# A change to a kernel

A Trainium2 kernel in Tile. Each change is traced through the code before it is run; then its result is given, and at the end why.

## The inputs

From the reference program:

~~~python
kernel_name = 'mk_sandwich_d1_jaxref_r4_4ece8e'
~~~

The reference program's inputs, by name, type and shape:

~~~text
L0_attn_x: float32 [16, 512, 256]
L0_attn_in_proj_w: float32 [1288, 256]
L0_attn_conv_w: float32 [768, 4]
L0_attn_conv_b: float32 [768]
L0_attn_dt_bias: float32 [8]
L0_attn_A_log: float32 [8]
L0_attn_D: float32 [8]
L0_attn_norm_w: float32 [512]
L0_attn_out_proj_w: float32 [256, 512]
L0_ffn_W1: float32 [1024, 256]
L0_ffn_b1: float32 [1024]
L0_ffn_W2: float32 [256, 1024]
L0_ffn_b2: float32 [256]
~~~

## The kernel

This version passes the check below.

~~~python
from contextlib import ExitStack
import concourse.bass as bass
import concourse.tile as tile
from concourse import mybir
from concourse.masks import make_identity
from concourse._compat import with_exitstack
F32 = mybir.dt.float32
BF16 = mybir.dt.bfloat16
AF = mybir.ActivationFunctionType
ALU = mybir.AluOpType
AX = mybir.AxisListType
PSUM = bass.MemoryType.PSUM
P = 128
L = 512
NC = L // P
DM = 256
DI = 512
NST = 128
NH = 8
HD = 64
CONV = DI + 2 * NST
NCV = CONV // P
DPROJ = 2 * DI + 2 * NST + NH
NJ = DI // P
FF = 1024
NF = FF // P
EPS = 1e-5
ATANH = [1.0 / k for k in (17, 15, 13, 11, 9, 7, 5, 3)]
@with_exitstack
def mamba_ffn_kernel(
    ctx: ExitStack,
    tc: tile.TileContext,
    x: bass.AP,
    w_in: bass.AP,
    conv_w: bass.AP,
    conv_b: bass.AP,
    dt_bias: bass.AP,
    a_log: bass.AP,
    d_skip: bass.AP,
    norm_w: bass.AP,
    w_out: bass.AP,
    w1: bass.AP,
    b1: bass.AP,
    w2: bass.AP,
    b2: bass.AP,
    out: bass.AP,
):
    nc = tc.nc
    NB = x.shape[0]
    const = ctx.enter_context(tc.tile_pool(name="const", bufs=1))
    io = ctx.enter_context(tc.tile_pool(name="io", bufs=3))
    sa = ctx.enter_context(tc.tile_pool(name="sa", bufs=2))
    three = ctx.enter_context(tc.tile_pool(name="three", bufs=3))
    one = ctx.enter_context(tc.tile_pool(name="one", bufs=1))
    big = ctx.enter_context(tc.tile_pool(name="big", bufs=4))
    sb = ctx.enter_context(tc.tile_pool(name="sb", bufs=2))
    small = ctx.enter_context(tc.tile_pool(name="small", bufs=3))
    dram = ctx.enter_context(tc.tile_pool(name="dram", bufs=2, space=bass.MemoryType.DRAM))
    ps_a = ctx.enter_context(tc.tile_pool(name="ps_a", bufs=4, space=PSUM))
    ps_tr = ctx.enter_context(tc.tile_pool(name="ps_tr", bufs=2, space=PSUM))
    ps_c = ctx.enter_context(tc.tile_pool(name="ps_c", bufs=2, space=PSUM))
    xin = {}
    def load_x(b):
        xt = io.tile([P, NC, DM], F32, tag="xin", name=f"xin_{b}")
        nc.sync.dma_start(xt, x[b].rearrange("(c p) d -> p c d", p=P))
        xin[b] = xt
    load_x(0)
    ident = const.tile([P, P], F32)
    make_identity(nc, ident)
    ones = const.tile([P, P], F32)
    nc.gpsimd.memset(ones, 1.0)
    incl = const.tile([P, P], F32)
    nc.gpsimd.affine_select(
        out=incl, in_=ones, compare_op=ALU.is_ge, fill=0.0, base=0,
        pattern=[[1, P]], channel_multiplier=-1,
    )
    after = const.tile([P, P], F32)
    nc.gpsimd.affine_select(
        out=after, in_=ones, compare_op=ALU.is_gt, fill=0.0, base=0,
        pattern=[[-1, P]], channel_multiplier=1,
    )
    rhs_e = const.tile([P, NC, NH, P], BF16)
    lhs_e = const.tile([P, NC, P], BF16)
    def exponent_constants():
        nc.gpsimd.affine_select(
            out=rhs_e[:, 0], in_=rhs_e[:, 0], compare_op=ALU.is_ge, fill=-1e30, base=126,
            pattern=[[0, NH], [1, P]], channel_multiplier=-2,
        )
        yield 1.0
        for j in range(3):
            nc.gpsimd.affine_select(
                out=rhs_e[:, 0], in_=rhs_e[:, 0], compare_op=ALU.not_equal, fill=-1.0, base=-j,
                pattern=[[-3, NH], [0, P]], channel_multiplier=1,
            )
            yield 1.0
        for j in range(2):
            nc.gpsimd.affine_select(
                out=lhs_e, in_=lhs_e, compare_op=ALU.not_equal, fill=1.0, base=126 - j,
                pattern=[[0, NC], [1, P]], channel_multiplier=-2,
            )
            yield 1.0
        nc.gpsimd.memset(lhs_e[0:27], 1.0)
        for c in range(1, NC):
            nc.scalar.copy(rhs_e[:, c], rhs_e[:, 0])
            yield 1.0
    mhalf = const.tile([P, NC], F32)
    nc.gpsimd.memset(mhalf, -0.5)
    win_sb = const.tile([P, 2, DI + CONV], F32)
    win_v = w_in.rearrange("(k p) n -> p k n", p=P)
    nc.sync.dma_start(win_sb[:, :, DI:], win_v[:, :, DI : DI + CONV])
    cw_sb = const.tile([P, NCV, 4], F32)
    nc.scalar.dma_start(cw_sb, conv_w)
    cb_sb = const.tile([P, NCV], F32)
    nc.scalar.dma_start(cb_sb, conv_b)
    nc.sync.dma_start(win_sb[:, :, 0:DI], win_v[:, :, 0:DI])
    wdt_sb = const.tile([P, 2, 32], F32)
    nc.gpsimd.memset(wdt_sb, 0.0)
    nc.sync.dma_start(wdt_sb[:, :, 0:NH], win_v[:, :, DI + CONV :])
    dtb = const.tile([P, 1], F32)
    nc.gpsimd.memset(dtb, 0.0)
    for b in range(1, min(3, NB)):
        load_x(b)
    alog = const.tile([P, NH], F32)
    nc.scalar.dma_start(alog, a_log.partition_broadcast(P))
    dsk = const.tile([P, NJ], F32)
    for q in range(2):
        nc.scalar.dma_start(
            dsk[q * HD : (q + 1) * HD, :],
            d_skip.rearrange("(j q) -> q j", q=2)[q].partition_broadcast(HD),
        )
    nw_sb = const.tile([P, DI // P], F32)
    nc.scalar.dma_start(nw_sb, norm_w)
    b1_sb = const.tile([P, NF], F32)
    nc.scalar.dma_start(b1_sb, b1)
    b2_sb = const.tile([P, DM], F32)
    nc.scalar.dma_start(b2_sb, b2.partition_broadcast(P))
    wo_sb = const.tile([P, DI // P, DM], F32)
    nc.sync.dma_start(wo_sb, w_out.rearrange("(k p) n -> p k n", p=P))
    w1_in = one.tile([P, NF, L], F32, tag="hT", name="w1_in")
    w1_sb = w1_in[:, 0 : 2 * FF // L, :].rearrange("p f t -> p (f t)").rearrange(
        "p (k n) -> p k n", k=2
    )
    nc.sync.dma_start(w1_sb, w1.rearrange("(k p) n -> p k n", p=P))
    w1_bf = const.tile([P, 2, FF], BF16)
    w2_sb = const.tile([P, NF, DM], F32)
    nc.sync.dma_start(w2_sb, w2.rearrange("(k p) n -> p k n", p=P))
    for c in range(NC):
        nc.sync.dma_start(dtb[32 * c : 32 * c + NH, :], dt_bias.rearrange("(h o) -> h o", o=1))
    negA = const.tile([P, NH], F32)
    nc.scalar.activation(negA, alog, AF.Exp)
    nc.vector.tensor_scalar_mul(negA, negA, -1.0)
    x3p_0 = one.tile([P, 3, 2, L], BF16, tag="x3p", name="low_2")
    ternaries = {
        1: (w1_sb, w1_in[:, 4:8, :].rearrange("p f t -> p (f t)"), w1_bf),
        2: (w2_sb, x3p_0.rearrange("p j k t -> p (j k t)")[:, 0 : 4 * L], w2_sb),
    }
    halves = {}
    def scales():
        for k in range(DI // P):
            nc.scalar.activation(
                wo_sb[:, k, :], wo_sb[:, k, :], AF.Copy, scale=nw_sb[:, k : k + 1]
            )
        for n, (w, low, _) in ternaries.items():
            part = small.tile([P, 1], F32, tag="tpart", name=f"tpart_{n}")
            nc.vector.tensor_reduce(part, w, AX.XY, ALU.add, apply_absolute_value=True)
            yield 2.0
            tot = ps_tr.tile([P, 512], F32, tag="tr", name=f"ttot_{n}")
            nc.tensor.matmul(tot[:, 0:1], ones, part, start=True, stop=True)
            half = const.tile([P, 1], F32, name=f"thalf_{n}")
            nc.vector.tensor_scalar(half, tot[:, 0:1], 1.0 / (DM * FF), 1e-8, ALU.mult, ALU.max)
            nc.vector.tensor_scalar_mul(half, half, 0.5)
            nhalf = const.tile([P, 1], F32, name=f"tnhalf_{n}")
            nc.vector.tensor_scalar_mul(nhalf, half, -1.0)
            flat = w.rearrange("p k n -> p (k n)")
            for j in range(4):
                at = slice(j * 512, (j + 1) * 512)
                nc.gpsimd.tensor_scalar(low[:, at], flat[:, at], nhalf, None, ALU.is_lt)
            halves[n] = half
            yield 1.0
    def ternary(n):
        w, low, dst = ternaries[n]
        flat, to = w.rearrange("p k n -> p (k n)"), dst.rearrange("p k n -> p (k n)")
        for j in range(4):
            at = slice(j * 512, (j + 1) * 512)
            nc.vector.scalar_tensor_tensor(
                to[:, at], flat[:, at], halves[n], low[:, at], ALU.is_gt, ALU.subtract
            )
            yield 1.0
    class Norm:
        def __init__(self, src, name):
            self.src = src
            self.st = small.tile([P, NC, 6], F32, tag="st", name=f"st_{name}")
            self.mv = small.tile([P, NC, 2], F32, tag="mv", name=f"mv_{name}")
            self.rs = small.tile([P, NC], F32, tag="rs", name=f"rs_{name}", bufs=4)
            self.off = small.tile([P, NC], F32, tag="off", name=f"off_{name}", bufs=6)
        def stats(self, *chunks):
            for c in chunks:
                nc.vector.bn_stats(self.st[:, c, :], self.src[:, c, :])
                nc.vector.bn_aggr(self.mv[:, c, :], self.st[:, c, :])
        def scale(self, lo, hi):
            rs = self.rs[:, lo:hi]
            nc.vector.tensor_scalar_add(rs, self.mv[:, lo:hi, 1], EPS)
            nc.gpsimd.tensor_tensor(rs, rs, mhalf[:, lo:hi], ALU.pow)
        def offset(self, lo, hi):
            nc.vector.tensor_scalar_mul(self.off[:, lo:hi], self.mv[:, lo:hi, 0], -1.0)
            self.scale(lo, hi)
            nc.gpsimd.tensor_tensor(
                self.off[:, lo:hi], self.off[:, lo:hi], self.rs[:, lo:hi], ALU.mult
            )
        def shift(self, lo, hi, more=None):
            self.scale(lo, hi)
            nc.gpsimd.tensor_tensor(
                self.off[:, lo:hi], self.mv[:, lo:hi, 0], self.rs[:, lo:hi], ALU.mult
            )
            if more is not None:
                nc.gpsimd.tensor_tensor(
                    self.off[:, lo:hi], self.off[:, lo:hi], more[:, lo:hi], ALU.add
                )
        def normal(self, dst, *chunks):
            for c in chunks:
                nc.scalar.activation(
                    dst[:, c, :], self.src[:, c, :], AF.Identity,
                    bias=self.off[:, c : c + 1], scale=self.rs[:, c : c + 1],
                )
        def apply(self, dst, *chunks):
            for c in chunks:
                nc.vector.tensor_scalar(
                    dst[:, c, :], self.src[:, c, :], self.rs[:, c : c + 1],
                    self.off[:, c : c + 1], ALU.mult, ALU.subtract,
                )
    def transposed(dst, src, name):
        for k in range(2):
            pt = ps_tr.tile([P, 512], F32, tag="tr", name=f"pt_{name}_{k}")
            for c in range(NC):
                nc.tensor.transpose(
                    pt[:, c * P : (c + 1) * P], src[:, c, k * P : (k + 1) * P], ident
                )
            nc.scalar.copy(dst[:, k, :], pt)
    def heads(t):
        return t.rearrange("p (h d) -> p h d", h=NH)
    def stage_a(b, kinds):
        x1, x1T = normed.pop(b)
        xbc = sa.tile([P, NCV, L], F32, tag="xbc", name=f"xbc_{b}")
        zs = three.tile([P, NJ, L], F32, tag="zs", name=f"zs_{b}")
        dt = sa.tile([P, NC, NH], F32, tag="dt", name=f"dt_{b}")
        seqs[b] = dict(x1=x1, dt=dt, xbc=xbc, zs=zs)
        late = []
        def block(m):
            pm = ps_a.tile([P, L], F32, tag="a", name=f"pm_{b}_{m}")
            for k in range(2):
                nc.tensor.matmul(
                    pm, win_sb[:, k, DI + m * P : DI + (m + 1) * P], x1T[:, k, :],
                    start=(k == 0), stop=(k == 1),
                )
            cv = sb.tile([P, L], F32, tag="cv", name=f"cv_{b}_{m}", bufs=3)
            nc.scalar.activation(cv, pm, AF.Copy, scale=cw_sb[:, m, 3:4])
            for j in range(1, 4):
                nc.vector.scalar_tensor_tensor(
                    cv[:, j:], pm[:, 0 : L - j], cw_sb[:, m, 3 - j : 4 - j], cv[:, j:],
                    ALU.mult, ALU.add,
                )
            while late:
                late.pop()()
            late.append(
                lambda: nc.scalar.activation(
                    xbc[:, m, :], cv, AF.Silu, bias=cb_sb[:, m : m + 1]
                )
            )
        def z_block(j):
            pz = ps_a.tile([P, L], F32, tag="a", name=f"pz_{b}_{j}")
            for k in range(2):
                nc.tensor.matmul(
                    pz, win_sb[:, k, j * P : (j + 1) * P], x1T[:, k, :],
                    start=(k == 0), stop=(k == 1),
                )
            nc.scalar.activation(zs[:, j, :], pz, AF.Silu)
        def dt_rows():
            pq = ps_a.tile([P, L], F32, tag="a", name=f"pq_{b}")
            for k in range(2):
                for c in range(NC):
                    nc.tensor.matmul(
                        pq[32 * c : 32 * (c + 1), 0:P], wdt_sb[:, k, :],
                        x1T[:, k, c * P : (c + 1) * P], start=(k == 0), stop=(k == 1),
                    )
            rows = small.tile([P, P], F32, tag="dtr", name=f"dtr_{b}", bufs=1)
            nc.scalar.activation(rows, pq[:, 0:P], AF.Identity, bias=dtb)
            return rows
        def dt_turned(rows):
            pq = ps_a.tile([P, L], F32, tag="a", name=f"pqt_{b}")
            nc.tensor.transpose(pq[:, 0:P], rows, ident)
            nc.vector.tensor_copy(
                dt, pq[:, 0:P].rearrange("p (c h) -> p c h", c=NC)[:, :, 0:NH]
            )
            neg = small.tile([P, NC * NH], F32, tag="sp_n", name=f"sp_n_{b}")
            df = dt.rearrange("p c h -> p (c h)")
            nc.vector.scalar_tensor_tensor(neg, df, -1.0, df, ALU.mult, ALU.min)
            nc.vector.tensor_scalar_min(neg, neg, -1e-7)
            seqs[b]["neg"] = neg
        blocks, zs_left = list(range(NCV)), list(range(NJ))
        for kind in kinds:
            if kind == "b":
                block(blocks.pop(0))
                yield 1.72
            elif kind == "z":
                z_block(zs_left.pop(0))
                yield 1.72
            elif kind == "d":
                rows = dt_rows()
                yield 0.6
            else:
                dt_turned(rows)
                yield 0.3
        seqs[b].update(late=late, block=block)
    def stage_a5(b):
        seqs[b].pop("block")(NCV - 1)
        yield 1.72
    def stage_a6(b):
        for act in seqs[b].pop("late"):
            act()
        yield 0.1
    def stage_a1(b):
        s = seqs[b]
        while s["late"]:
            s["late"].pop()()
        s["sil"] = small.tile([P, NC * NH], F32, tag="sp_s", name=f"sp_s_{b}")
        nc.scalar.activation(s["sil"], s["neg"], AF.Silu)
        yield 0.1
    def stage_a0(b):
        norm = Norm(xin[b], f"a{b}")
        norm.stats(0, 1)
        yield 0.2
        norm.stats(2, 3)
        norm.offset(0, NC)
        yield 0.4
        x1 = three.tile([P, NC, DM], F32, tag="x1", name=f"x1_{b}")
        norm.normal(x1, 0, 1, 2, 3)
        normed[b] = x1
        yield 0.4
    def stage_t0(b):
        x1 = normed[b]
        x1T = one.tile([P, 2, L], F32, tag="x1T", name=f"x1T_{b}")
        transposed(x1T, x1, f"a{b}")
        normed[b] = x1, x1T
        yield 0.9
    def stage_a2(b):
        W = NC * NH
        dt, neg, sil = seqs[b]["dt"], seqs[b].pop("neg"), seqs[b].pop("sil")
        df = dt.rearrange("p c h -> p (c h)")
        z = small.tile([P, W], F32, tag="sp_z", name=f"sp_z_{b}", bufs=1)
        nc.vector.scalar_tensor_tensor(z, neg, 2.0, sil, ALU.mult, ALU.subtract)
        nc.vector.reciprocal(z, z)
        nc.vector.tensor_mul(z, z, sil)
        e = small.tile([P, W], F32, tag="sp_e", name=f"sp_e_{b}", bufs=1)
        nc.vector.tensor_mul(e, z, z)
        yield 0.15
        acc = small.tile([P, W], F32, tag="sp_a", name=f"sp_a_{b}", bufs=1)
        nc.vector.tensor_scalar_mul(acc, e, ATANH[0])
        for k in ATANH[1:4]:
            nc.vector.scalar_tensor_tensor(acc, acc, k, e, ALU.add, ALU.mult)
        yield 0.15
        for k in ATANH[4:]:
            nc.vector.scalar_tensor_tensor(acc, acc, k, e, ALU.add, ALU.mult)
        yield 0.15
        nc.vector.scalar_tensor_tensor(acc, acc, 1.0, z, ALU.add, ALU.mult)
        nc.vector.tensor_scalar_max(df, df, 0.0)
        nc.vector.scalar_tensor_tensor(df, acc, 2.0, df, ALU.mult, ALU.add)
        a = small.tile([P, NC, NH], F32, tag="a", name=f"a_{b}")
        nc.vector.tensor_tensor(a, dt, negA.unsqueeze(1).to_broadcast([P, NC, NH]), ALU.mult)
        yield 0.25
        sums_of(b, a)
        yield 0.3
    def sums_of(b, a):
        W = NC * NH
        af = a.rearrange("p c h -> p (c h)")
        pd = ps_tr.tile([P, 512], F32, tag="tr", name=f"pd_{b}")
        for i, tri in enumerate((after, ones)):
            nc.tensor.matmul(pd[:, i * W : (i + 1) * W], tri, af, start=True, stop=True)
        nc.tensor.matmul(pd[0:W, 2 * W : 2 * W + P], af, incl, start=True, stop=True)
        sums = small.tile([P, 2, W], F32, tag="sums", name=f"sums_{b}")
        nc.vector.tensor_copy(sums.rearrange("p i w -> p (i w)"), pd[:, 0 : 2 * W])
        pc = pd[0:W, 2 * W : 2 * W + P]
        cum = small.tile([W, P], F32, tag="dtr", name=f"cum_{b}", bufs=1)
        nc.scalar.copy(cum, pc)
        cp = small.tile([W, 3, P], BF16, tag="cp", name=f"cp_{b}", bufs=1)
        rest = small.tile([W, P], F32, tag="cr", name=f"cr_{b}", bufs=1)
        nc.vector.tensor_copy(cp[:, 0, :], pc)
        nc.vector.tensor_sub(rest, pc, cp[:, 0, :])
        nc.vector.tensor_copy(cp[:, 1, :], rest)
        nc.vector.tensor_sub(cp[:, 2, :], rest, cp[:, 1, :])
        away = dram.tile([NC, NH, 3, P], BF16, tag="away", name=f"away_{b}")
        nc.sync.dma_start(away.rearrange("c h j t -> (c h) j t"), cp)
        nc.sync.dma_start(
            lhs_e[0:24], away.rearrange("c h j t -> (h j) c t")
        )
        nc.sync.dma_start(
            rhs_e[24:27].rearrange("j c h t -> j (c h) t"),
            away.rearrange("c h j t -> j (c h) t"),
        )
        seqs[b].update(sums=sums, cum=cum)
    def stage_b0(b):
        s = seqs[b]
        s["dec"] = small.tile([P, 2, NC, NH], F32, tag="dec", name=f"dec_{b}")
        nc.scalar.activation(
            s["dec"].rearrange("p i c h -> p (i c h)"), s["sums"].rearrange("p i w -> p (i w)"),
            AF.Exp,
        )
        cum = s.pop("cum")
        nc.scalar.activation(cum, cum, AF.Exp)
        s["way"] = dram.tile([NC * NH, P], F32, tag="way", name=f"way_{b}")
        nc.sync.dma_start(s["way"], cum)
        yield 0.1
    def stage_d(b):
        s = seqs[b]
        s["ct"] = one.tile([P, NC - 1, NH, P], F32, tag="ct", name=f"ct_{b}")
        nc.sync.dma_start(
            s["ct"].rearrange("p c h t -> p (c h t)"),
            s.pop("way")[NH:, :].rearrange("w t -> (w t)").partition_broadcast(P),
        )
        yield 0.1
    def stage_e(b):
        s = seqs[b]
        xbc, ct = s["xbc"], s["ct"]
        for c in range(1, NC):
            nc.gpsimd.tensor_tensor(
                ct[:, c - 1], ct[:, c - 1],
                xbc[:, 5, c * P : (c + 1) * P].unsqueeze(1).to_broadcast([P, NH, P]), ALU.mult,
            )
            yield 0.7 if c == 1 else 0.15
    def stage_b1(b, lo, hi):
        mts = seqs[b].setdefault("mts", [])
        for c in range(lo, hi):
            n = f"{b}_{c}"
            mt = big.tile([P, NH, P], F32, tag="mt", name=f"mt_{n}")
            for q in range(2):
                hs = slice(4 * q, 4 * q + 4)
                pe = ps_a.tile([P, 512], F32, tag="a", name=f"pe_{n}_{q}")
                nc.tensor.matmul(
                    pe, lhs_e[:, c, :], rhs_e[:, c, hs, :].rearrange("p h t -> p (h t)"),
                    start=True, stop=True,
                )
                nc.scalar.activation(mt[:, hs, :].rearrange("p h t -> p (h t)"), pe, AF.Exp)
                yield 0.25
            mts.append(mt)
    def stage_b2(b):
        s = seqs[b]
        dt, xbc, zs, dec, mts = s["dt"], s["xbc"], s["zs"], s["dec"], s["mts"]
        ct = s.pop("ct")
        def over_d(t):
            return t.unsqueeze(2).to_broadcast([P, NH, HD])
        s["rms"] = small.tile([P, NC], F32, tag="rms", name=f"rms_{b}")
        sq = small.tile([P, NC, P], F32, tag="sq", name=f"sq_{b}", bufs=1)
        def squares(c, y):
            nc.scalar.activation(y, zs[:, :, c * P : (c + 1) * P], AF.Square)
            nc.gpsimd.tensor_tensor(y[:, 0:2, :], y[:, 0:2, :], y[:, 2:4, :], ALU.add)
            nc.gpsimd.tensor_tensor(sq[:, c, :], y[:, 0, :], y[:, 1, :], ALU.add)
        def root(lo, hi):
            pss = ps_tr.tile([P, 512], F32, tag="tr", name=f"pss_{b}_{lo}")
            for c in range(lo, hi):
                nc.tensor.matmul(
                    pss[:, c : c + 1], sq[:, c, :], ones[:, 0:1], start=True, stop=True
                )
            rms = s["rms"][:, lo:hi]
            nc.vector.tensor_scalar(rms, pss[:, lo:hi], 1.0 / DI, EPS, ALU.mult, ALU.add)
            nc.gpsimd.tensor_tensor(rms, rms, mhalf[:, lo:hi], ALU.pow)
        def prepare(c):
            n = f"{b}_{c}"
            tok = slice(c * P, (c + 1) * P)
            px = ps_a.tile([P, 512], F32, tag="a", name=f"px_{n}")
            for m in range(4):
                nc.tensor.transpose(px[:, m * P : (m + 1) * P], xbc[:, m, tok], ident)
            xdt = sb.tile([P, DI], F32, tag="xdt", name=f"xdt_{n}")
            nc.vector.tensor_tensor(heads(xdt), heads(px), over_d(dt[:, c, :]), ALU.mult)
            pg = ps_tr.tile([P, 512], F32, tag="tr", name=f"pg_{n}")
            nc.tensor.matmul(pg[:, 0:P], xbc[:, 4, tok], xbc[:, 5, tok], start=True, stop=True)
            nc.tensor.transpose(pg[:, P : 2 * P], xbc[:, 4, tok], ident)
            cbt = pg[:, 0:P]
            nc.vector.tensor_tensor(cbt, cbt, incl, ALU.mult)
            bT = xend = None
            if c < NC - 1:
                bT = sb.tile([P, P], F32, tag="bT", name=f"bT_{n}")
                nc.vector.tensor_copy(bT, pg[:, P : 2 * P])
                xend = sb.tile([P, DI], F32, tag="xend", name=f"xend_{n}")
                nc.gpsimd.tensor_tensor(
                    heads(xend), heads(xdt), over_d(dec[:, 0, c, :]), ALU.mult
                )
            nc.vector.scalar_tensor_tensor(
                mts[c], mts[c], 1.0, cbt.unsqueeze(1).to_broadcast([P, NH, P]), ALU.min, ALU.mult
            )
            return xdt, bT, xend
        state = None
        ready = prepare(0)
        yield 0.8
        ready_1 = prepare(1)
        yield 0.8
        for c in range(NC):
            n = f"{b}_{c}"
            tok = slice(c * P, (c + 1) * P)
            xdt, bT, xend = ready
            if c < NC - 1:
                pst = ps_a.tile([P, DI], F32, tag="a", name=f"pst_{n}")
                nc.tensor.matmul(pst, bT, xend, start=True, stop=True)
                nstate = sb.tile([P, DI], F32, tag="state", name=f"state_{n}")
                if c == 0:
                    nc.scalar.copy(nstate, pst)
                else:
                    nc.gpsimd.tensor_tensor(
                        heads(nstate), heads(state), over_d(dec[:, 1, c, :]), ALU.mult
                    )
                    nc.vector.tensor_tensor(nstate, pst, nstate, ALU.add)
                yield 0.9
            py = ps_a.tile([P, NJ, P], F32, tag="a", name=f"py_{n}")
            for j in range(NJ):
                for h in (2 * j, 2 * j + 1):
                    nc.tensor.matmul(
                        py[h % 2 * HD : (h % 2 + 1) * HD, j, :], xdt[:, h * HD : (h + 1) * HD],
                        mts[c][:, h, :], start=True, stop=(c == 0),
                    )
                if c == 0:
                    continue
                for h in (2 * j, 2 * j + 1):
                    nc.tensor.matmul(
                        py[h % 2 * HD : (h % 2 + 1) * HD, j, :], state[:, h * HD : (h + 1) * HD],
                        ct[:, c - 1, h, :], start=False, stop=True,
                    )
            y = sb.tile([P, NJ, P], F32, tag="yt", name=f"y_{n}")
            for j in range(NJ):
                nc.vector.scalar_tensor_tensor(
                    y[:, j, :], xbc[:, j, tok], dsk[:, j : j + 1], py[:, j, :],
                    ALU.mult, ALU.add,
                )
            nc.gpsimd.tensor_tensor(zs[:, :, tok], y, zs[:, :, tok], ALU.mult)
            yield 1.1 if c == 0 else 2.2
            ready = ready_1
            if c + 2 < NC:
                ready_1 = prepare(c + 2)
                yield 0.8
            if c < NC - 1:
                squares(c, y)
                state = nstate
        yield 1.4
        root(0, NC - 1)
        s.update(squares=lambda: squares(NC - 1, y), root=lambda: root(NC - 1, NC))
    def stage_c1(b):
        s = seqs[b]
        g, x1 = s["zs"], s["x1"]
        att = one.tile([P, NC, DM], F32, tag="att", name=f"att_{b}")
        s.pop("squares")()
        rms = s["rms"]
        last = b == NB - 1
        if last:
            x2 = io.tile([P, NC, DM], F32, tag="xin", name=f"x2_{b}")
            rests = io.tile([P, NC, DM], F32, tag="xin", name=f"rests_{b}")
            rests = rests.rearrange("p c d -> p (c d)").rearrange("p (k t) -> p k t", k=2)
        else:
            x2 = one.tile([P, NC, DM], F32, tag="x2", name=f"x2_{b}")
        x3 = one.tile([P, NC, DM], F32, tag="att", name=f"x3_{b}")
        norm_c, norm_f = Norm(att, f"c{b}"), Norm(x2, f"f{b}")
        def second_stream(lo, hi):
            for c in range(lo, hi):
                nc.vector.scalar_tensor_tensor(
                    x2[:, c, :], att[:, c, :], norm_c.rs[:, c : c + 1], xin[b][:, c, :],
                    ALU.mult, ALU.add,
                )
                norm_f.stats(c)
            norm_f.offset(lo, hi)
        yield 0.05
        for c in range(NC):
            if last:
                po = ps_a.tile([P, L], F32, tag="a", name=f"po_{b}_{c}")
            else:
                po = ps_c.tile([P, L], F32, tag="c", name=f"po_{b}_{c}")
            for k in range(NJ):
                nc.tensor.matmul(
                    po[:, 0:DM], g[:, k, c * P : (c + 1) * P], wo_sb[:, k, :],
                    start=(k == 0), stop=(k == NJ - 1),
                )
            if c == 2:
                s.pop("root")()
            nc.vector.scalar_tensor_tensor(
                att[:, c, :], po[:, 0:DM], rms[:, c : c + 1], x1[:, c, :], ALU.mult, ALU.add
            )
            norm_c.stats(c)
            if c % 2 == 1:
                norm_c.shift(c - 1, c + 1)
            if c == 3:
                second_stream(0, 2)
                second_stream(2, 4)
                if b + 3 < NB:
                    load_x(b + 3)
            yield (0.1, 0.07, 0.01, 0.33)[c]
        norm_f.normal(x3, 0, 1, 2, 3)
        yield 0.22
        if not last:
            rests = one.tile([P, 2, L], F32, tag="o", name=f"rests_{b}")
        x3p = one.tile([P, 3, 2, L], BF16, tag="x3p", name=f"x3p_{b}")
        for k in range(2):
            pt = ps_tr.tile([P, 512], F32, tag="tr", name=f"pt_f{b}_{k}")
            for c in range(NC):
                nc.tensor.transpose(
                    pt[:, c * P : (c + 1) * P], x3[:, c, k * P : (k + 1) * P], ident
                )
            nc.scalar.copy(x3p[:, 0, k, :], pt)
            nc.vector.tensor_sub(rests[:, k, :], pt, x3p[:, 0, k, :])
        yield 0.12
        for k in range(2):
            nc.scalar.copy(x3p[:, 1, k, :], rests[:, k, :])
            nc.gpsimd.tensor_sub(x3p[:, 2, k, :], rests[:, k, :], x3p[:, 1, k, :])
        s.update(x2=x2, x3p=x3p, shift=norm_c.off)
    def stage_c2(b):
        s = seqs.pop(b)
        x2, x3p, shift = s["x2"], s["x3p"], s["shift"]
        hT = one.tile([P, NF, L], F32, tag="hT", name=f"hT_{b}")
        def passes(ph, f, lo, hi):
            for j in range(lo, hi):
                for k in range(2):
                    nc.tensor.matmul(
                        ph, w1_bf[:, k, f * P : (f + 1) * P], x3p[:, j, k, :],
                        start=(j == 0 and k == 0), stop=(j == 2 and k == 1),
                    )
        def bent(ph, f):
            nc.scalar.activation(hT[:, f, :], ph, AF.Gelu, bias=b1_sb[:, f : f + 1])
        phs = [ps_c.tile([P, L], F32, tag="c", name=f"ph_{b}_{f}") for f in range(2)]
        for f in range(2):
            passes(phs[f], f, 0, 2)
            yield 0.86
        for f in range(2):
            passes(phs[f], f, 2, 3)
            bent(phs[f], f)
            yield 0.44
        for f in range(2, NF):
            ph = ps_c.tile([P, L], F32, tag="c", name=f"ph_{b}_{f}")
            passes(ph, f, 0, 3)
            bent(ph, f)
            yield 1.3
        o = one.tile([P, NC, DM], F32, tag="o", name=f"o_{b}")
        norm_o = Norm(o, f"o{b}")
        def finish(lo, hi):
            norm_o.apply(o, *range(lo, hi))
            nc.gpsimd.tensor_tensor(o[:, lo:hi], o[:, lo:hi], x2[:, lo:hi], ALU.add)
            nc.sync.dma_start(
                out[b].rearrange("(c p) d -> p c d", p=P)[:, lo:hi], o[:, lo:hi]
            )
        for c in range(NC):
            pf = ps_c.tile([P, L], F32, tag="c", name=f"pf_{b}_{c}")
            for f in range(NF):
                nc.tensor.matmul(
                    pf[:, 0:DM], hT[:, f, c * P : (c + 1) * P], w2_sb[:, f, :],
                    start=(f == 0), stop=(f == NF - 1),
                )
                if f % 2 == 1 and f < NF - 1:
                    yield 0.86
            nc.vector.tensor_tensor(o[:, c, :], pf[:, 0:DM], b2_sb, ALU.add)
            norm_o.stats(c)
            if b == NB - 1:
                norm_o.shift(c, c + 1, shift)
                finish(c, c + 1)
                yield 0.86
                continue
            if c % 2 == 1:
                norm_o.shift(c - 1, c + 1, shift)
            if c == 2:
                finish(0, 2)
            yield 0.86
        if b < NB - 1:
            endings.append(lambda: finish(2, 4))
    def chain(*stages):
        for st in stages:
            yield from st
    def interleave(*streams):
        live = [[g, w, lo, hi, 0.0] for g, w, lo, hi in streams]
        while live:
            at = [lo + (hi - lo) * done / w for _, w, lo, hi, done in live]
            i = at.index(min(at))
            step = next(live[i][0], None)
            if step is None:
                live.pop(i)
            else:
                live[i][4] += step
    def ending():
        while endings:
            endings.pop()()
        yield 0.1
    seqs = {}
    normed = {}
    endings = []
    E_WORK = 1.0
    A0_WORK, T0_WORK, A_WORK, A2_WORK, B1_WORK, B2_WORK = 1.0, 0.9, 18.1, 1.0, 0.5, 14.9
    C1_WORK, C2_WORK = 1.0, 24.2
    EVEN, BESIDE = "bzbdzbtzbzbb", "bbdtzbzbzbz"
    ordered = {
        mybir.EngineType.PE, mybir.EngineType.Activation, mybir.EngineType.Pool,
        mybir.EngineType.DVE,
    }
    def run(stage):
        for _ in stage:
            pass
    with tc.manual_schedule(engines=ordered):
        nc.vector.memset(rhs_e[:, 0], 0.0)
        nc.vector.memset(lhs_e, 0.0)
        interleave(
            (
                chain(stage_a0(0), stage_t0(0), stage_a(0, EVEN)),
                A0_WORK + T0_WORK + A_WORK, 0.0, 1.0,
            ),
            (exponent_constants(), 9.0, 0.15, 0.9),
            (stage_a0(1), A0_WORK, 0.4, 0.9),
        )
        run(stage_t0(1))
        run(stage_a1(0))
        interleave(
            (stage_a2(0), A2_WORK, 0.0, 0.6),
            (scales(), 6.0, 0.35, 0.9),
            (stage_a(1, EVEN), A_WORK, 0.0, 1.0),
        )
        run(stage_a1(1))
        run(stage_b0(0))
        run(stage_d(0))
        for i in range(NB - 1):
            if i > 0:
                interleave(
                    (ending(), 0.1, 0.0, 0.01),
                    *([(ternary(2), 4.0, 0.1, 0.7)] if i == 1 else []),
                    *([(stage_a6(i), 0.1, 0.02, 0.03)] if i > 1 else []),
                    (stage_a(i + 1, BESIDE), A_WORK - 1.72, 0.0, 1.0),
                    (stage_c1(i - 1), C1_WORK, 0.0, 1.0),
                    (stage_e(i), E_WORK, 0.06, 1.0),
                )
                run(stage_a1(i + 1))
            second = [
                (stage_b0(i + 1), 0.1, 0.5, 0.51),
                (stage_b1(i + 1, 0, 2), 2 * B1_WORK, 0.68, 0.8),
                (stage_b1(i + 1, 2, 3), B1_WORK, 0.86, 0.9),
                (stage_b1(i + 1, 3, 4), B1_WORK, 0.95, 0.99),
            ]
            if i > 0:
                second.append((stage_c2(i - 1), C2_WORK, 0.02, 1.0))
                second.append((stage_b2(i), B2_WORK, 0.0, 0.98))
                second.append((stage_a2(i + 1), A2_WORK, 0.15, 0.5))
                second.append((stage_a5(i + 1), 1.7, 0.58, 0.66))
            else:
                second.append((stage_b1(0, 0, NC), 4 * B1_WORK, 0.0, 0.1))
                second.append((stage_e(0), E_WORK, 0.0, 0.3))
                second.append((stage_b2(0), B2_WORK, 0.04, 0.98))
                second.append((stage_a2(1), A2_WORK, 0.03, 0.5))
                second.append((ternary(1), 4.0, 0.3, 0.7))
            second.append((stage_d(i + 1), 0.1, 0.92, 0.93))
            if i + 2 < NB:
                second.append((stage_a0(i + 2), A0_WORK, 0.6, 0.9))
                second.append((stage_t0(i + 2), T0_WORK, 0.94, 0.97))
            interleave(*second)
        run(stage_a6(NB - 1))
        interleave(
            (ending(), 0.1, 0.05, 0.06),
            (stage_e(NB - 1), E_WORK, 0.0, 0.25),
            (stage_c1(NB - 2), C1_WORK, 0.0, 0.4),
            (stage_b2(NB - 1), B2_WORK, 0.0, 0.53),
            (stage_c2(NB - 2), C2_WORK, 0.4, 0.98),
            (stage_c1(NB - 1), C1_WORK, 0.54, 1.0),
        )
        interleave((ending(), 0.1, 0.05, 0.06), (stage_c2(NB - 1), C2_WORK, 0.0, 1.0))
def kernel(
    L0_attn_x, L0_attn_in_proj_w, L0_attn_conv_w, L0_attn_conv_b, L0_attn_dt_bias, L0_attn_A_log,
    L0_attn_D, L0_attn_norm_w, L0_attn_out_proj_w, L0_ffn_W1, L0_ffn_b1, L0_ffn_W2, L0_ffn_b2,
):
    import numpy as np
    import concourse.bacc as bacc
    from concourse.bass_utils import run_bass_kernel_spmd
    def columns(v):
        return np.asarray(v).reshape(-1, P).T
    laid_out = {
        "x": L0_attn_x,
        "w_in": np.asarray(L0_attn_in_proj_w).T,
        "conv_w": np.asarray(L0_attn_conv_w).reshape(NCV, P, 4).transpose(1, 0, 2),
        "conv_b": columns(L0_attn_conv_b),
        "dt_bias": L0_attn_dt_bias,
        "a_log": L0_attn_A_log,
        "d_skip": L0_attn_D,
        "norm_w": columns(L0_attn_norm_w),
        "w_out": np.asarray(L0_attn_out_proj_w).T,
        "w1": np.asarray(L0_ffn_W1).T,
        "b1": columns(L0_ffn_b1),
        "w2": np.asarray(L0_ffn_W2).T,
        "b2": L0_ffn_b2,
    }
    nc = bacc.Bacc("TRN2", target_bir_lowering=False, num_devices=1)
    arrays, args = {}, []
    for name, v in laid_out.items():
        v = np.ascontiguousarray(v)
        arrays[f"in_{name}"] = v
        args.append(
            nc.dram_tensor(f"in_{name}", v.shape, mybir.dt.from_np(v.dtype), kind="ExternalInput").ap()
        )
    shape = arrays["in_x"].shape
    args.append(nc.dram_tensor("out_0", shape, F32, kind="ExternalOutput").ap())
    with tile.TileContext(nc) as tc:
        mamba_ffn_kernel(tc, *args)
    r = run_bass_kernel_spmd(nc, [arrays], core_ids=[0])
    return r.results[0]["out_0"]
~~~

## The check

Each version is built for the chip and then run in the instruction-level simulator with its race detector on. The run must end, and the outputs must be finite and agree with the reference within bounds. A version can fail by a data race, a semaphore race, a deadlock, NaN or inf, wrong values, a read of memory that it has not written, or a refusal by the build. The simulator fills memory that was never written with NaN and refuses most reads of bytes that still belong to an earlier tile. Tile gives a tile its slot at its first write; tiles of one tag take their slots in the order in which the code first writes them, while other ready work may be reordered; a deadlock over slots is found when the kernel is built.

## Change 1, to the kernel above

~~~diff
--- before.py
+++ after.py
@@ -116,10 +116,10 @@
     wdt_sb = const.tile([P, 2, 32], F32)
     nc.gpsimd.memset(wdt_sb, 0.0)
     nc.sync.dma_start(wdt_sb[:, :, 0:NH], win_v[:, :, DI + CONV :])
-    dtb = const.tile([P, 1], F32)
-    nc.gpsimd.memset(dtb, 0.0)
     for b in range(1, min(3, NB)):
         load_x(b)
+    dtb = const.tile([P, NH], F32)
+    nc.scalar.dma_start(dtb, dt_bias.partition_broadcast(P))
     alog = const.tile([P, NH], F32)
     nc.scalar.dma_start(alog, a_log.partition_broadcast(P))
     dsk = const.tile([P, NJ], F32)
@@ -144,8 +144,6 @@
     w1_bf = const.tile([P, 2, FF], BF16)
     w2_sb = const.tile([P, NF, DM], F32)
     nc.sync.dma_start(w2_sb, w2.rearrange("(k p) n -> p k n", p=P))
-    for c in range(NC):
-        nc.sync.dma_start(dtb[32 * c : 32 * c + NH, :], dt_bias.rearrange("(h o) -> h o", o=1))
     negA = const.tile([P, NH], F32)
     nc.scalar.activation(negA, alog, AF.Exp)
     nc.vector.tensor_scalar_mul(negA, negA, -1.0)
@@ -162,7 +160,8 @@
             )
         for n, (w, low, _) in ternaries.items():
             part = small.tile([P, 1], F32, tag="tpart", name=f"tpart_{n}")
-            nc.vector.tensor_reduce(part, w, AX.XY, ALU.add, apply_absolute_value=True)
+            flat = w.rearrange("p k n -> p (k n)")
+            nc.scalar.activation(low, flat, AF.Abs, accum_out=part)
             yield 2.0
             tot = ps_tr.tile([P, 512], F32, tag="tr", name=f"ttot_{n}")
             nc.tensor.matmul(tot[:, 0:1], ones, part, start=True, stop=True)
@@ -171,7 +170,6 @@
             nc.vector.tensor_scalar_mul(half, half, 0.5)
             nhalf = const.tile([P, 1], F32, name=f"tnhalf_{n}")
             nc.vector.tensor_scalar_mul(nhalf, half, -1.0)
-            flat = w.rearrange("p k n -> p (k n)")
             for j in range(4):
                 at = slice(j * 512, (j + 1) * 512)
                 nc.gpsimd.tensor_scalar(low[:, at], flat[:, at], nhalf, None, ALU.is_lt)
@@ -283,13 +281,14 @@
                         x1T[:, k, c * P : (c + 1) * P], start=(k == 0), stop=(k == 1),
                     )
             rows = small.tile([P, P], F32, tag="dtr", name=f"dtr_{b}", bufs=1)
-            nc.scalar.activation(rows, pq[:, 0:P], AF.Identity, bias=dtb)
+            nc.scalar.copy(rows, pq[:, 0:P])
             return rows
         def dt_turned(rows):
             pq = ps_a.tile([P, L], F32, tag="a", name=f"pqt_{b}")
             nc.tensor.transpose(pq[:, 0:P], rows, ident)
-            nc.vector.tensor_copy(
-                dt, pq[:, 0:P].rearrange("p (c h) -> p c h", c=NC)[:, :, 0:NH]
+            nc.vector.tensor_tensor(
+                dt, pq[:, 0:P].rearrange("p (c h) -> p c h", c=NC)[:, :, 0:NH],
+                dtb.unsqueeze(1).to_broadcast([P, NC, NH]), ALU.add,
             )
             neg = small.tile([P, NC * NH], F32, tag="sp_n", name=f"sp_n_{b}")
             df = dt.rearrange("p c h -> p (c h)")
@@ -319,9 +318,12 @@
             act()
         yield 0.1
     def stage_a1(b):
+        late = seqs[b]["late"]
+        while late:
+            late.pop()()
+        yield from stage_sil(b)
+    def stage_sil(b):
         s = seqs[b]
-        while s["late"]:
-            s["late"].pop()()
         s["sil"] = small.tile([P, NC * NH], F32, tag="sp_s", name=f"sp_s_{b}")
         nc.scalar.activation(s["sil"], s["neg"], AF.Silu)
         yield 0.1
@@ -444,7 +446,7 @@
     def stage_b2(b):
         s = seqs[b]
         dt, xbc, zs, dec, mts = s["dt"], s["xbc"], s["zs"], s["dec"], s["mts"]
-        ct = s.pop("ct")
+        ct = s["ct"]
         def over_d(t):
             return t.unsqueeze(2).to_broadcast([P, NH, HD])
         s["rms"] = small.tile([P, NC], F32, tag="rms", name=f"rms_{b}")
@@ -686,7 +688,7 @@
     E_WORK = 1.0
     A0_WORK, T0_WORK, A_WORK, A2_WORK, B1_WORK, B2_WORK = 1.0, 0.9, 18.1, 1.0, 0.5, 14.9
     C1_WORK, C2_WORK = 1.0, 24.2
-    EVEN, BESIDE = "bzbdzbtzbzbb", "bbdtzbzbzbz"
+    FIRST, SECOND, BESIDE = "bdbtbzbzbzbz", "bdbtzbzbzbzb", "bbdtzbzbzbz"
     ordered = {
         mybir.EngineType.PE, mybir.EngineType.Activation, mybir.EngineType.Pool,
         mybir.EngineType.DVE,
@@ -699,50 +701,53 @@
         nc.vector.memset(lhs_e, 0.0)
         interleave(
             (
-                chain(stage_a0(0), stage_t0(0), stage_a(0, EVEN)),
+                chain(stage_a0(0), stage_t0(0), stage_a(0, FIRST)),
                 A0_WORK + T0_WORK + A_WORK, 0.0, 1.0,
             ),
-            (exponent_constants(), 9.0, 0.15, 0.9),
-            (stage_a0(1), A0_WORK, 0.4, 0.9),
+            (exponent_constants(), 9.0, 0.1, 0.5),
+            (stage_a0(1), A0_WORK, 0.096, 0.5),
+            (chain(stage_sil(0), stage_a2(0)), 0.1 + A2_WORK, 0.42, 0.85),
         )
         run(stage_t0(1))
-        run(stage_a1(0))
+        run(stage_a6(0))
         interleave(
-            (stage_a2(0), A2_WORK, 0.0, 0.6),
-            (scales(), 6.0, 0.35, 0.9),
-            (stage_a(1, EVEN), A_WORK, 0.0, 1.0),
-        )
-        run(stage_a1(1))
-        run(stage_b0(0))
-        run(stage_d(0))
-        for i in range(NB - 1):
-            if i > 0:
-                interleave(
-                    (ending(), 0.1, 0.0, 0.01),
-                    *([(ternary(2), 4.0, 0.1, 0.7)] if i == 1 else []),
-                    *([(stage_a6(i), 0.1, 0.02, 0.03)] if i > 1 else []),
-                    (stage_a(i + 1, BESIDE), A_WORK - 1.72, 0.0, 1.0),
-                    (stage_c1(i - 1), C1_WORK, 0.0, 1.0),
-                    (stage_e(i), E_WORK, 0.06, 1.0),
-                )
-                run(stage_a1(i + 1))
+            (stage_a(1, SECOND), A_WORK, 0.0, 0.8),
+            (stage_b0(0), 0.1, 0.1, 0.11),
+            (stage_d(0), 0.1, 0.11, 0.12),
+            (stage_b1(0, 0, NC), 4 * B1_WORK, 0.12, 0.1201),
+            (stage_b2(0), B2_WORK, 0.2, 0.9),
+            (stage_e(0), E_WORK, 0.22, 0.65),
+            (scales(), 6.0, 0.3, 0.6),
+            (chain(stage_sil(1), stage_a2(1)), 0.1 + A2_WORK, 0.3, 0.75),
+            (stage_a0(2), A0_WORK, 0.6, 0.85),
+            (ternary(1), 4.0, 0.75, 0.95),
+            (stage_a6(1), 0.1, 0.86, 0.861),
+            (stage_b0(1), 0.1, 0.88, 0.881),
+            (stage_b1(1, 0, 2), 2 * B1_WORK, 0.89, 0.9),
+            (stage_b1(1, 2, 4), 2 * B1_WORK, 0.94, 0.98),
+            (stage_d(1), 0.1, 0.95, 0.96),
+            (stage_t0(2), T0_WORK, 0.96, 1.0),
+        )
+        for i in range(1, NB - 1):
+            interleave(
+                (ending(), 0.1, 0.0, 0.01),
+                *([(ternary(2), 4.0, 0.1, 0.7)] if i == 1 else []),
+                *([(stage_a6(i), 0.1, 0.02, 0.03)] if i > 1 else []),
+                (stage_a(i + 1, BESIDE), A_WORK - 1.72, 0.0, 1.0),
+                (stage_c1(i - 1), C1_WORK, 0.0, 1.0),
+                (stage_e(i), E_WORK, 0.06, 1.0),
+            )
+            run(stage_a1(i + 1))
             second = [
                 (stage_b0(i + 1), 0.1, 0.5, 0.51),
                 (stage_b1(i + 1, 0, 2), 2 * B1_WORK, 0.68, 0.8),
                 (stage_b1(i + 1, 2, 3), B1_WORK, 0.86, 0.9),
                 (stage_b1(i + 1, 3, 4), B1_WORK, 0.95, 0.99),
             ]
-            if i > 0:
-                second.append((stage_c2(i - 1), C2_WORK, 0.02, 1.0))
-                second.append((stage_b2(i), B2_WORK, 0.0, 0.98))
-                second.append((stage_a2(i + 1), A2_WORK, 0.15, 0.5))
-                second.append((stage_a5(i + 1), 1.7, 0.58, 0.66))
-            else:
-                second.append((stage_b1(0, 0, NC), 4 * B1_WORK, 0.0, 0.1))
-                second.append((stage_e(0), E_WORK, 0.0, 0.3))
-                second.append((stage_b2(0), B2_WORK, 0.04, 0.98))
-                second.append((stage_a2(1), A2_WORK, 0.03, 0.5))
-                second.append((ternary(1), 4.0, 0.3, 0.7))
+            second.append((stage_c2(i - 1), C2_WORK, 0.02, 1.0))
+            second.append((stage_b2(i), B2_WORK, 0.0, 0.98))
+            second.append((stage_a2(i + 1), A2_WORK, 0.15, 0.5))
+            second.append((stage_a5(i + 1), 1.7, 0.58, 0.66))
             second.append((stage_d(i + 1), 0.1, 0.92, 0.93))
             if i + 2 < NB:
                 second.append((stage_a0(i + 2), A0_WORK, 0.6, 0.9))
~~~

### Trace

1. The hunks, in order.
   - `dtb` becomes `[P, NH]`, loaded by one broadcast DMA. The `memset` and the four small DMAs go.
   - The `scales` sum of absolute values moves to ScalarE, with `accum_out=part` and its main output in `low`. `flat` is defined earlier.
   - `dt_rows` copies without a bias. `dt_turned` adds `dtb` from `[P, NC, NH]` broadcast.
   - `stage_a1` is split and `stage_sil` appears.
   - `stage_b2` reads `s["ct"]` instead of popping it.
   - The block orders become FIRST, SECOND and BESIDE.
   - The prologue is merged: stages of sequences 0 and 1 share two interleaves, and the loop starts at 1. This touches tags `dtr`, `mt`, `ct`, `x1T`, and the constants `lhs_e` and `rhs_e`.

2. `dtb`. Formerly partition 32c+h held the bias of head h, before the transpose. After the transpose the tokens are on partitions and column 32c+h holds head h. The add uses columns 0..7 of each group of 32, with `dtb[:, h]` on every partition. The values are the same. It has one PSUM input (`pq`) and one SBUF input, which VectorE allows. The unused columns of `rows` come from zeroed columns of `wdt_sb`, so they are written.

3. `scales`. `low` for n=1 is `w1_in[:, 4:8, :]`, 2048 fp32 columns beside `w1_sb`'s 2048. For n=2 it is 4*512 = 2048 bf16 columns of `x3p_0`. `flat` is 2*1024 or 8*256 = 2048 columns, so the shapes agree. The GpSimd `is_lt` overwrites `low` later, and Tile orders that write after write. ScalarE's accumulator output adds its fp32 results, so `part` is unaffected by bf16 in `low`.

4. First interleave. The main stream has weight 20.0. `t` is finished at 1.0+0.9+1.72+0.6+1.72+0.3 = 6.24, position 0.312, and `stage_sil(0)` starts at 0.42, so `neg` exists. `exponent_constants` emits its last copy at 0.1+0.4*8/9 = 0.456. `sums_of(0)` comes at 0.42+0.43*0.8/1.1 = 0.733. The constants are therefore written before the DMAs that overlay rows 0:27. FIRST holds six b and four z, so `run(stage_a6(0))` finds `late`.

5. Is `ct` multiplied before it is read in the second interleave? `stage_e(0)` emits its multiplies at 0.22, 0.521 and 0.586. `stage_b2(0)` reads them for c=1 at 0.2+0.7*5.3/14.9 = 0.449, for c=2 at 0.632 (done 9.2), and for c=3 at 0.736 (done 11.4). Each write precedes its read in the code. `stage_d(0)` at 0.11 creates `ct` before `s["ct"]` at 0.2.

6. `mt` has four slots. `stage_b1(0, 0, NC)` fills all four around 0.12. `mt_1_0` begins at 0.89, after the last matmul on `mt_0_3` at 0.736, so no later reader in code order holds a slot. `sums_of(1)` at 0.3+0.45*0.8/1.1 = 0.627 rewrites `lhs_e` after the matmuls of `stage_b1(0)`. `stage_a(1)` ends at 0.8, before `stage_a6(1)` at 0.86. `stage_t0(2)` at 0.96 takes `x1T` after that.

7. Tag `dtr` is used twice with one slot: `rows = small.tile([P, P], F32, tag="dtr", ..., bufs=1)` and `cum = small.tile([W, P], F32, tag="dtr", ..., bufs=1)`. Which tile owns the slot when the second interleave begins? `rows_0` is finished with at its transpose in the first interleave. `cum_0` is then first written by `nc.scalar.copy(cum, pc)` in `sums_of(0)`. Its last users are in `stage_b0(0)`: `nc.scalar.activation(cum, cum, AF.Exp)` and `nc.sync.dma_start(s["way"], cum)`. That stage does not run before the interleave, and the `run(stage_b0(0))` line is gone. It is a stream with `lo` 0.1.

8. Where does `rows_1` fall? `stage_a(1, SECOND)` starts at 0.0 with weight 18.1 over 0..0.8. Its first step is `b`, done 1.72, position 0.8*1.72/18.1 = 0.076. That is below 0.1, so `interleave` picks it again, and the second letter of SECOND is `d`. `dt_rows` emits `nc.scalar.copy(rows, pq[:, 0:P])` and the position becomes 0.8*2.32/18.1 = 0.1025. Only then is `stage_b0(0)` at 0.1 the minimum.

9. ScalarE's order in the code is therefore: copy into `rows_1`, later Exp of `cum_0`. The copy needs the only `dtr` slot, which is freed after the Exp and the `way` DMA. The Exp stands behind the copy on the same engine, and `tc.manual_schedule(engines=ordered)` lists `Activation`, so it cannot be pulled ahead. The Trainium skill on PSUM likewise describes ScalarE's queue as strict FIFO. The `way` DMA reads the Exp's result, so it waits as well. The cycle is closed.

10. Did the earlier order have the same shape? There `d` of EVEN came at 0.8-free position 5.16/18.1 = 0.285 and `sums_of(0)` at 0.42, so `rows_1` was written before `cum_0`. `cum_0` waited for the PE transpose at 9.2/18.1 = 0.508, on another engine, with nothing on PE before it needing `cum_0`. `stage_b0(0)` ran afterwards. No cycle existed. In the loop, `stage_b0(i)` also finishes before `dt_rows` of i+1. The fault is confined to this new prologue.

11. Weighing. The arithmetic changes and the `ct`, `mt` and constant orders hold. The `dtr` slot is requested for `rows_1` while `cum_0` still needs a later ScalarE instruction. This follows from the fixed emission order, so it does not depend on timing, and slots are settled at build time. The expected first failure is a deadlock over the `dtr` slot, found when the kernel is built.

Verdict before the run: it deadlocks (chance of passing: 4 in 100).

### Result

The version deadlocked.

~~~text
DeadlockException: Deadlock detected!
Tile xin_3_924 (needed by I-925, InstDMACopy from kernel.py::65) is waiting for a slot of tag 'xin' of pool 'io' (bufs=3); all of that tag's slots are held by xin_0_90, xin_1_117, xin_2_119.
Tile dtr_1_389 (needed by I-390, InstTensorCopy from kernel.py::284) is waiting for a slot of tag 'dtr' of pool 'small' (bufs=1); all of that tag's slots are held by cum_0_326.
Tile pe_0_1_0_415 (needed by I-416, InstMatmult from kernel.py::439) is waiting for a slot of tag 'a' of pool 'ps_a' (bufs=4); all of that tag's slots are held by pe_0_0_0_408, pe_0_0_1_411, pm_1_1_396, pq_1_380.
If the tiles on a line above must be live at the same time, raise bufs= for their tag or give some of them another tag.
  line 800, in kernel: with tile.TileContext(nc) as tc:
~~~

## Trying a fix

Steps 7 to 9 found this fault: `dtr_1_389`, wanted by I-390 at line 284, waits for the single `dtr` slot held by `cum_0_326`. `stage_b0(0)`, which finishes `cum_0`, must be emitted before `rows_1`; only its start position 0.1 in the merged interleave is wrong.

~~~diff
--- before.py
+++ after.py
@@ -713,5 +713,5 @@
         interleave(
             (stage_a(1, SECOND), A_WORK, 0.0, 0.8),
-            (stage_b0(0), 0.1, 0.1, 0.11),
+            (stage_b0(0), 0.1, 0.05, 0.06),
             (stage_d(0), 0.1, 0.11, 0.12),
             (stage_b1(0, 0, NC), 4 * B1_WORK, 0.12, 0.1201),
~~~

After the first block `stage_a(1, SECOND)` stands at 0.076, so `stage_b0(0)` at 0.05 goes next and ends at 0.06, before the `d` step. `cum_0` then needs nothing behind the copy into `rows_1`. No slot or space is added, and `stage_d(0)` still follows. `cum_1` comes after the transpose of `rows_1`. What remains is a fault hidden so far, such as the ScalarE sum shifting a ternary threshold; recounted orders of the other tags hold. Chance of passing: 90 in 100.

The patched version passed the check.

The run confirms that the earlier position of `stage_b0(0)` removes the cycle and that no other fault shows in the check; the patched version was not run on a chip. The patch cures the fault for the check and keeps the merged prologue. `rows_1` still waits for the `way` DMA of `cum_0`, as the single slot requires. A later `d` in `SECOND` is another place to mend; no run tested it.

## Why change 1 failed

The deciding rule comes from the message and the code: a single slot may not be requested on an ordered engine ahead of an instruction on that engine which the holder needs for its release. Before the change `run(stage_b0(0))` came after the whole interleave that wrote both tiles, and `rows_1` preceded `cum_0` there, so `cum_0` waited only for a PE transpose.

On a chip. The build stops while the instructions are being ordered, so no program exists and nothing reaches a chip.

The trace in hindsight. The forecast before the first run was right, by the right cause, and steps 7 to 9 decided it. The positions in steps 4 to 10 hold when recounted. One remark in step 2 is false: the unused entries of `rows` lie on partitions 32c+8 to 32c+31, since the columns of `wdt_sb` become output partitions of the matmul, and they become columns only after the transpose. They are written all the same, so nothing rests on the slip. The failing run settles that the build finds the cycle, and does not test the arithmetic of steps 2 and 3. Those lines stand unchanged in the patched version, which passed the comparison as a whole.

To carry over. When stages are moved between interleaves under a manual schedule, list the tiles of each tag in the new emission order. Where a tile must wait for a slot, check that nothing which the holder's release needs, directly or through other waits, stands behind the new tile's first write on that write's ordered engine. A release on another engine may stand later in the code, as the transpose of `rows_1` did before the change, if nothing that it needs, and nothing ahead of it on its own ordered engine, waits for the new tile.
